# Attention output packed two head groups per 128 partitions, with the output bias moved from the projection matmul to its evacuation

A Trainium2 kernel in raw Bass, reviewed for correctness before it was run.

## The reference

~~~python
import numpy as np
import jax
import jax.numpy as jnp
def _softmax(x, axis=-1):
    return jax.nn.softmax(x, axis=axis)
def _gelu(x):
    return jax.nn.gelu(x, approximate=True)
def _silu(x):
    return jax.nn.silu(x)
def _sigmoid(x):
    return jax.nn.sigmoid(x)
def _layernorm(x, axis=-1, eps=1e-05):
    m = jnp.mean(x, axis=axis, keepdims=True)
    v = jnp.var(x, axis=axis, keepdims=True)
    return (x - m) / jnp.sqrt(v + eps)
def _scatter_add(tgt, idx, src, axis=0):
    return tgt.at[idx].add(src)
def _segment_sum(src, seg, n):
    return jax.ops.segment_sum(src, seg, n)
kernel_name = 'mk_prb_d1_jaxref_r8_8197c9'
def setup_inputs(seed: int=0):
    np.random.seed(seed)
    _w = jnp.asarray
    def _L0_attn_setup():
        import jax, jax.numpy as jnp
        import numpy as np
        D_MODEL = 256
        H = 16
        D_K = D_MODEL // H
        key = jax.random.key(seed)
        ks = jax.random.split(key, 9)
        b, n, d = (2, 256, D_MODEL)
        s = 1.0 / np.sqrt(d)
        return {'x': jax.random.normal(ks[0], (b, n, d), jnp.float32), 'Wq': jax.random.normal(ks[1], (d, d), jnp.float32) * s, 'bq': jax.random.normal(ks[2], (d,), jnp.float32) * 0.01, 'Wk': jax.random.normal(ks[3], (d, d), jnp.float32) * s, 'bk': jax.random.normal(ks[4], (d,), jnp.float32) * 0.01, 'Wv': jax.random.normal(ks[5], (d, d), jnp.float32) * s, 'bv': jax.random.normal(ks[6], (d,), jnp.float32) * 0.01, 'Wo': jax.random.normal(ks[7], (d, d), jnp.float32) * s, 'bo': jax.random.normal(ks[8], (d,), jnp.float32) * 0.01}
    _L0_attn_in = _L0_attn_setup()
    def _L0_ffn_setup():
        import jax, jax.numpy as jnp
        import numpy as np
        H = 256
        E = 16
        K = 4
        I = 176
        IS = 176 * 2
        B, S = (1, 128)
        key = jax.random.key(seed)
        ks = jax.random.split(key, 9)
        scale = 0.02
        return {'hidden_states': jax.random.normal(ks[0], (B, S, H), dtype=jnp.float32), 'gate_w': jax.random.normal(ks[1], (E, H), dtype=jnp.float32) * scale, 'w_gate': jax.random.normal(ks[2], (E, H, I), dtype=jnp.float32) * scale, 'w_up': jax.random.normal(ks[3], (E, H, I), dtype=jnp.float32) * scale, 'w_down': jax.random.normal(ks[4], (E, I, H), dtype=jnp.float32) * scale, 'sw_gate': jax.random.normal(ks[5], (H, IS), dtype=jnp.float32) * scale, 'sw_up': jax.random.normal(ks[6], (H, IS), dtype=jnp.float32) * scale, 'sw_down': jax.random.normal(ks[7], (IS, H), dtype=jnp.float32) * scale}
    _L0_ffn_in = _L0_ffn_setup()
    _d = {'L0_attn_x': _L0_attn_in['x'], 'L0_attn_Wq': _L0_attn_in['Wq'], 'L0_attn_bq': _L0_attn_in['bq'], 'L0_attn_Wk': _L0_attn_in['Wk'], 'L0_attn_bk': _L0_attn_in['bk'], 'L0_attn_Wv': _L0_attn_in['Wv'], 'L0_attn_bv': _L0_attn_in['bv'], 'L0_attn_Wo': _L0_attn_in['Wo'], 'L0_attn_bo': _L0_attn_in['bo'], 'L0_ffn_gate_w': _L0_ffn_in['gate_w'], 'L0_ffn_w_gate': _L0_ffn_in['w_gate'], 'L0_ffn_w_up': _L0_ffn_in['w_up'], 'L0_ffn_w_down': _L0_ffn_in['w_down'], 'L0_ffn_sw_gate': _L0_ffn_in['sw_gate'], 'L0_ffn_sw_up': _L0_ffn_in['sw_up'], 'L0_ffn_sw_down': _L0_ffn_in['sw_down']}
    _x0 = _d['L0_attn_x']
    _d['L0_attn_x'] = jax.random.normal(jax.random.fold_in(jax.random.key(seed), 1), (4, 1024, 256), dtype=_x0.dtype)
    del _x0
    return _d
def reference(L0_attn_x, L0_attn_Wq, L0_attn_bq, L0_attn_Wk, L0_attn_bk, L0_attn_Wv, L0_attn_bv, L0_attn_Wo, L0_attn_bo, L0_ffn_gate_w, L0_ffn_w_gate, L0_ffn_w_up, L0_ffn_w_down, L0_ffn_sw_gate, L0_ffn_sw_up, L0_ffn_sw_down):
    def _L0_attn_ref(x, Wq, bq, Wk, bk, Wv, bv, Wo, bo):
        import jax, jax.numpy as jnp
        import numpy as np
        D_MODEL = 256
        H = 16
        D_K = D_MODEL // H
        b, n, d = x.shape
        h, dk = (H, D_K)
        def split_heads(t):
            return t.reshape(b, n, h, dk).transpose(0, 2, 1, 3)
        q = split_heads(x @ Wq + bq)
        k = split_heads(x @ Wk + bk)
        v = split_heads(x @ Wv + bv)
        scores = jnp.einsum('bhqd,bhkd->bhqk', q, k) / jnp.sqrt(jnp.float32(dk))
        causal = jnp.tril(jnp.ones((n, n), dtype=bool))
        scores = jnp.where(causal[None, None], scores, -jnp.inf)
        attn = jax.nn.softmax(scores, axis=-1)
        out = jnp.einsum('bhqk,bhkd->bhqd', attn, v)
        out = out.transpose(0, 2, 1, 3).reshape(b, n, d)
        return out @ Wo + bo
    def _L0_ffn_ref(hidden_states, gate_w, w_gate, w_up, w_down, sw_gate, sw_up, sw_down):
        import jax, jax.numpy as jnp
        import numpy as np
        H = 256
        E = 16
        K = 4
        I = 176
        IS = 176 * 2
        B, S = (1, 128)
        orig_shape = hidden_states.shape
        x = hidden_states.reshape(-1, H)
        T = x.shape[0]
        logits = jnp.einsum('th,eh->te', x, gate_w)
        scores = jax.nn.softmax(logits, axis=-1)
        topk_w, topk_idx = jax.lax.top_k(scores, K)
        topk_w = topk_w / jnp.sum(topk_w, axis=-1, keepdims=True)
        combine = jnp.zeros((T, E), dtype=x.dtype)
        combine = combine.at[jnp.arange(T)[:, None], topk_idx].add(topk_w)
        g = jnp.einsum('th,ehi->tei', x, w_gate)
        u = jnp.einsum('th,ehi->tei', x, w_up)
        a = jax.nn.silu(g) * u
        a = a * combine[:, :, None]
        y = jnp.einsum('tei,eih->th', a, w_down)
        sg = x @ sw_gate
        su = x @ sw_up
        y = y + jax.nn.silu(sg) * su @ sw_down
        return y.reshape(orig_shape)
    x = L0_attn_x
    xn = _layernorm(x, axis=-1)
    x = x + _L0_attn_ref(xn, L0_attn_Wq, L0_attn_bq, L0_attn_Wk, L0_attn_bk, L0_attn_Wv, L0_attn_bv, L0_attn_Wo, L0_attn_bo) + _L0_ffn_ref(xn, L0_ffn_gate_w, L0_ffn_w_gate, L0_ffn_w_up, L0_ffn_w_down, L0_ffn_sw_gate, L0_ffn_sw_up, L0_ffn_sw_down)
    return x
_drawn_inputs = setup_inputs
def setup_inputs(seed=0):
    import zlib
    import numpy as np
    out = dict(_drawn_inputs(seed))
    spreads = {}
    factors = {'L0_attn_bq': 64.0,
     'L0_attn_bk': 64.0,
     'L0_attn_bv': 36.409,
     'L0_attn_bo': 39.848,
     'L0_ffn_gate_w': 8.0,
     'L0_ffn_w_gate': 8.0,
     'L0_ffn_w_up': 8.0,
     'L0_ffn_w_down': 7.998,
     'L0_ffn_sw_gate': 2.907,
     'L0_ffn_sw_up': 2.878,
     'L0_ffn_sw_down': 2.875,
     'L0_attn_Wq': 3.5,
     'L0_attn_Wk': 3.512,
     'L0_attn_Wv': 2.761}
    for name, (base, spread) in spreads.items():
        noise = np.random.default_rng([zlib.crc32(name.encode()), seed]).standard_normal(out[name].shape)
        drawn = base * np.exp(spread * noise) if base else spread * noise
        out[name] = jnp.asarray(drawn.astype(out[name].dtype))
    for name, factor in factors.items():
        out[name] = (out[name] * factor).astype(out[name].dtype)
    return out
~~~

## The kernel before

This version passed the check below.

Parts that the change does not touch are left out, as marked.

~~~python
from contextlib import ExitStack
import concourse.bass as bass
from concourse import mybir
F32 = mybir.dt.float32
F16 = mybir.dt.float16
BF16 = mybir.dt.bfloat16
I32 = mybir.dt.int32
U32 = mybir.dt.uint32
ALU = mybir.AluOpType
ACT = mybir.ActivationFunctionType
AX = mybir.AxisListType
P = 128
XS = 64.0
WS = 256.0
HS = 8.0
PASSES = [(0, 0), (0, 1), (1, 0)]
QS = 4.0
ONES = 1024.0
HALVES = 2
TERMS = 3
NB = 3
MASKED = -1e30
LN_EPS = 1e-5
def token_mixer_with_experts(nc, x, wq, bq, wk, bk, wv, bv, wo, bo,
                             gate_w, w_gate, w_up, w_down, sw_gate, sw_up, sw_down, out):
    B, N, D = x.shape
    T = B * N
    E, _, I = w_gate.shape
    SH = sw_gate.shape[1] // I
    EW = E + SH
    H, DK = 16, D // 16
    TOPK = 4
    HC = D // P
    IP = I // 2
    TT = T // P
    CH = 512
    NCH = T // CH
    TPC = CH // P
    HG = H // 4
    NG = B * HG
    KT = N // P
    QC = N // CH
    UT = T * TOPK // P + E
    RS = UT * P
    STK = TERMS * DK
    STM = STK + 2
    VW = 4 * (DK + 1)
# ... lines 48 to 50 left out
    xrow_d = nc.dram_tensor("xrow_d", (T + P, 2 * D), F16).ap()
    xcol_d = nc.dram_tensor("xcol_d", (TT, P, 4 * P), F16).ap()
    q_d = nc.dram_tensor("q_d", (B, HALVES, HG, 2, DK, 2, N), F16).ap()
    k_d = nc.dram_tensor("k_d", (B, HALVES, HG, 2, DK, 2, N), F16).ap()
    v_d = nc.dram_tensor("v_d", (B, HG, P, KT * VW), F32).ap()
    slot_d = nc.dram_tensor("slot_d", (RS, 2), I32).ap()
    acc_d = nc.dram_tensor("acc_d", (T + P, D), F32).ap()
    rsum_d = nc.dram_tensor("rsum_d", (2, 4, N), F32).ap()
    keep = ExitStack()
    with keep:
        def alloc(ctx):
            def sb(name, shape, dt=F32):
                return ctx.enter_context(nc.sbuf_tensor(name, shape, dt))
            def ps(name, shape, dt=F32):
                return ctx.enter_context(nc.psum_tensor(name, shape, dt))
            def sem(name):
                return ctx.enter_context(nc.semaphore(name))
            return sb, ps, sem
        sb, _, sem = alloc(keep)
        ident16 = sb("ident16", [P, P], F16)
        idh = sb("idh", [P, 2, P], BF16)
        ident = sb("ident", [P, P])
        gu_w = sb("gu_w", [P, EW, 2, HC, 2 * I], F16)
        dn_w = sb("dn_w", [IP, EW, 2, 2, D], F16)
        woP = sb("woP", [P, HG, D])
        maskq = sb("maskq", [P, 2, P], BF16)
        keepk = sb("keepk", [P, P])
        logits = sb("logits", [P, TT, E])
        entry = sb("entry", [P, TT * TOPK, 2], I32)
        slot_i = sb("slot_i", [P, TT * TOPK], I32)
        tile_e = sb("tile_e", [1, UT], I32)
        Qs = sb("Qs", [P, NB, 2, N], F16)
        Ks = sb("Ks", [P, NB, 2, N], F16)
        Vs = sb("Vs", [P, NB, KT * VW + 2 * DK])
        qk_in = [sem(f"qk_in{i}") for i in range(NB)]
        v_in = [sem(f"v_in{i}") for i in range(NB)]
        s = Kernel()
        s.x, s.wq, s.bq, s.wk, s.bk, s.wv, s.bv, s.wo = x, wq, bq, wk, bk, wv, bv, wo
        s.bo, s.gate_w, s.w_gate, s.w_up, s.w_down, s.sw_gate, s.sw_up, s.sw_down = bo, gate_w, w_gate, w_up, w_down, sw_gate, sw_up, sw_down
        s.xf, s.out, s.xrow_d, s.xcol_d, s.q_d, s.k_d, s.v_d, s.slot_d = xf, out, xrow_d, xcol_d, q_d, k_d, v_d, slot_d
        s.rsum_d, s.alloc, s.ident16, s.idh, s.ident, s.gu_w, s.dn_w, s.woP = rsum_d, alloc, ident16, idh, ident, gu_w, dn_w, woP
        s.maskq, s.keepk, s.logits, s.entry, s.slot_i, s.tile_e, s.B, s.N = maskq, keepk, logits, entry, slot_i, tile_e, B, N
        s.D, s.T, s.E, s.I, s.SH, s.EW, s.H, s.DK = D, T, E, I, SH, EW, H, DK
        s.TOPK, s.HC, s.IP, s.TT, s.CH, s.NCH, s.TPC, s.HG = TOPK, HC, IP, TT, CH, NCH, TPC, HG
        s.NG, s.KT, s.QC, s.UT, s.RS, s.STK, s.STM = NG, KT, QC, UT, RS, STK, STM
        s.VW, s.Qs, s.Ks, s.Vs, s.qk_in, s.v_in, s.acc_d = VW, Qs, Ks, Vs, qk_in, v_in, acc_d
        prepare(nc, s)
        route(nc, s)
        attention_and_experts(nc, s)
class Kernel:
    pass
def wait_apart(eng, sem, value, passed):
    eng.wait_ge(sem, value)
    eng.sem_inc(passed, 1)
def load_keys_and_queries(sp, s, g):
    b, hg, buf = g // s.HG, g % s.HG, g % NB
    for e in range(2):
        for dst, src, blocks in ((s.Ks, s.k_d, ((0, 0), (1, 1), (2, 0))), (s.Qs, s.q_d, ((0, 0), (1, 0), (2, 1)))):
            for n, a in blocks:
                r = 64 * e + n * s.DK
                sp.dma_start(dst[r:r + s.DK, buf].rearrange("r j t -> r (j t)"),
                             src[b, a, hg, e].rearrange("r j t -> r (j t)")).then_inc(s.qk_in[buf], 16)
QK_LOADS = 12
def load_values(sp, s, g):
    b, hg, buf = g // s.HG, g % s.HG, g % NB
    sp.dma_start(s.Vs[:, buf, 0:s.KT * s.VW], s.v_d[b, hg]).then_inc(s.v_in[buf], 16)
def prepare(nc, s):
    D, E, HC, H, DK, TT, TPC, CH, NCH = s.D, s.E, s.HC, s.H, s.DK, s.TT, s.TPC, s.CH, s.NCH
    I, IP, HG, SH = s.I, s.IP, s.HG, s.SH
    MO = D // P
    EPC = E // NCH
    assert EPC == SH == 2 and NCH % 2 == 0 and NCH >= 6 and s.QC == 2 and s.HG == 2 * MO
    with ExitStack() as ctx:
        sb, ps, sem = s.alloc(ctx)
# ... lines 125 to 133 left out
        X = sb("X", [P, 2, TPC, D])
        XN = sb("XN", [P, TPC, D])
        XR = sb("XR", [P, 2, TPC, 2, D], F16)
        XT = sb("XT", [P, 2, TPC, 2, HC, P], F16)
# ... lines 138 to 144 left out
        F = sb("F", [P, 2, CH])
        F2 = sb("F2", [P, 4, HALVES, CH], F16)
        V = sb("V", [P, HG * TPC * 4, DK + 1])
        Vg = V[:, :, :].rearrange("p (g j h) e -> p g j h e", g=HG, j=TPC)
        tp = [ps(f"tp{i}", [P, 2, 4 * P], F16) for i in range(2)]
        qk = [ps(f"qk{i}", [P, CH]) for i in range(2)]
        vp = [ps(f"vp{i}", [P, 2, D]) for i in range(2)]
        lg = ps("lg", [P, TPC, E])
        gt = ps("gt", [P, HC, E])
        sp_passed = sem("sp_passed"); dve_passed = sem("dve_passed")
        const_set = sem("const_set"); const_made = sem("const_made"); wo_clear = sem("wo_clear"); wo_in = sem("wo_in")
        gu_in = [sem(f"gu_in{i}") for i in range(EPC)]; hi_made = sem("hi_made"); lo_made = sem("lo_made")
        w_in = sem("w_in"); w_scaled = sem("w_scaled"); b_in = sem("b_in"); w_hi = sem("w_hi"); w_lo = sem("w_lo"); v_ones = sem("v_ones"); k_ones = sem("k_ones"); half_made = sem("half_made"); b_scaled = sem("b_scaled")
        gt_done = sem("gt_done"); gt_out = sem("gt_out")
        x_in = [sem("x_in0"), sem("x_in1")]
        stats = sem("stats"); aggr = sem("aggr"); ve_done = sem("ve_done"); rv_done = sem("rv_done")
        rstd_done = sem("rstd_done"); nw_done = sem("nw_done"); xn_done = sem("xn_done"); xhi = sem("xhi"); xlo = sem("xlo")
# ... lines 162 to 179 left out
        def _(sp):
# ... lines 181 to 183 left out
            for i, b in enumerate((s.bq, s.bk)):
                for hg in range(HG):
                    m, g = hg // 2, hg % 2
                    sp.dma_start(bqk[g * P // 2:(g + 1) * P // 2, i, m:m + 1],
                                 b.rearrange("(g j e r o) -> g e r j o", g=HG, j=2, e=2, o=1)[hg],
                                 allow_slow_non_contiguous=True).then_inc(b_in, 16)
            sp.dma_start(bvb[:, :], s.bv.rearrange("(a n) -> a n", a=1).broadcast_to([P, D])).then_inc(b_in, 16)
            sp.wait_ge(wo_clear, 1)
            for hg in range(HG):
                for h in range(4):
                    r = (4 * hg + h) * DK
                    sp.dma_start(s.woP[32 * h:32 * h + DK, hg, :], s.wo[r:r + DK, :]).then_inc(wo_in, 16)
            sp.dma_start(s.woP[DK:DK + 1, 0, :], s.bo.rearrange("(a n) -> a n", a=1)).then_inc(wo_in, 16)
            def store_rows(c, p):
                wait_apart(sp, xlo, TPC * (c + 1), sp_passed)
                sp.dma_start(s.xrow_d[bass.ds(c * CH, CH), :].rearrange("(j p) d -> p j d", p=P),
                             XR[:, p].rearrange("p j a d -> p j (a d)")).then_inc(xr_st, 16)
            def step(c, p, first, last):
                wait_apart(sp, xt_done, TPC * (c + 1), sp_passed)
                sp.dma_start(s.xcol_d[bass.ds(c * TPC, TPC)].rearrange("j p f -> p j f"),
                             XT[:, p].rearrange("p j a c t -> p j (a c t)")).then_inc(xt_st, 16)
                for i in range(4):
                    dst, m = (s.q_d, s.k_d)[i // MO], i % MO
                    b = c // 2 if isinstance(c, int) else (c - p) // 2
                    wait_apart(sp, f2_done, 4 * c + i + 1, sp_passed)
                    sp.dma_start(dst[bass.ds(b, 1), :, 2 * m:2 * m + 2, :, :, :, p * CH:(p + 1) * CH]
# ... lines 210 to 218 left out
            over_steps(sp, step)
            sp.wait_ge(wo_in, 16 * (4 * HG + 1))
            sp.wait_ge(xr_st, 16 * NCH)
            sp.wait_ge(xt_st, 16 * NCH)
# ... lines 223 to 226 left out
        def _(pool):
# ... lines 228 to 239 left out
            last = pool.memset(s.keepk[:, :], 3.0e38)
            last.then_inc(const_set, 1)
            pool.wait_ge(const_set, 1)
            for t in (s.ident16, s.ident):
                last = pool.affine_select(out=t[:, :], in_=t[:, :], compare_op=ALU.not_equal, fill=1.0, base=0,
                                          pattern=[[-1, P]], channel_multiplier=1)
            last.then_inc(const_made, 1)
            for n in range(SH):
                c = slice(n * I, (n + 1) * I)
                load_expert(n, s.sw_gate[:, c], s.sw_up[:, c], s.sw_down[c, :])
            pool.memset(V[:, :, DK:DK + 1], 1.0).then_inc(v_ones, 1)
            pool.memset(s.woP[:, :, :], 0.0).then_inc(wo_clear, 1)
            for b in range(NB):
                pool.memset(s.Vs[:, b, s.KT * s.VW:], 0.0)
            pool.memset(s.Ks[:, :, :, :], ONES).then_inc(k_ones, 1)
            pool.wait_ge(k_ones, 1)
            pool.wait_ge(const_made, 1)
            def halves(t, compare, fill, sign):
                for e in range(2):
                    part = t[64 * e:64 * e + 64]
# ... lines 260 to 267 left out
            pool.affine_select(out=s.keepk[:, :], in_=s.keepk[:, :], compare_op=ALU.is_ge, fill=0.0, base=0,
                               pattern=[[1, P]], channel_multiplier=-1).then_inc(const_made, 1)
            pool.wait_ge(const_made, 2)
            def step(c, p, first, last):
                if not last:
# ... lines 273 to 287 left out
        def _(act):
# ... lines 289 to 339 left out
            for i in range(2):
                for h in range(HC):
                    to = F[:, i, h * D:(h + 1) * D].rearrange("p (g e r j) -> p e g r j", g=HG, e=2, j=2)
                    of = w32[:, i, h].rearrange("p (g j e r) -> p e g r j", g=HG, e=2, j=2)
                    for e in range(2):
                        act.activation(to[:, e], of[:, e], ACT.Copy, scale=WS).then_inc(w_scaled, 1)
            for i in range(2):
                act.wait_ge(w_scaled, 2 * HC * (i + 1))
# ... lines 348 to 358 left out
        def _(dve):
# ... lines 360 to 362 left out
            def variances(c, p):
                dve.wait_ge(x_in[p], (c // 2 + 1) * 16 if isinstance(c, int) else (c + 2 - p) * 8)
                for j in range(TPC):
                    dve.bn_stats(st6[:, j], X[:, p, j]).then_inc(stats, 1)
# ... lines 367 to 371 left out
                dve.wait_ge(aggr, TPC * (c + 1))
                dve.tensor_scalar(re_[:, :], mv[:, :, 1], LN_EPS, None, ALU.add).then_inc(ve_done, 1)
                dve.wait_ge(ve_done, c + 1)
                dve.reciprocal(rv[:, :], re_[:, :]).then_inc(rv_done, 1)
            def normalise(c, p):
# ... lines 377 to 383 left out
                for j in range(TPC):
                    dve.tensor_scalar(XN[:, j], X[:, p, j], mv[:, j, 0:1], rfin[:, j:j + 1],
                                      ALU.subtract, ALU.mult).then_inc(xn_done, 1)
            def rows_low(c, p):
                for j in range(TPC):
# ... lines 389 to 393 left out
            def values(c, i):
# ... lines 395 to 397 left out
                for g in range(HG):
                    gc = slice(4 * g * DK, 4 * (g + 1) * DK)
                    dve.scalar_tensor_tensor(
                        out=Vg[:, g, 2 * i:2 * i + 2, :, 0:DK],
                        in0=vp[i][:, :, gc].rearrange("p j (h e) -> p j h e", h=4), scalar=1.0 / (XS * WS),
                        in1=bvb[:, gc].rearrange("p (j h e) -> p j h e", j=1, h=4).broadcast_to([P, 2, 4, DK]),
                        op0=ALU.mult, op1=ALU.add).then_inc(v_out, 1)
            def weights_low(c, n):
                (gh, gl), (dh, dl) = expert_parts(c, n)
                done = n if c is None else SH + c * EPC + n
                dve.wait_ge(hi_made, 2 * done + 1)
                dve.scalar_tensor_tensor(out=gl, in0=gu[:, n], scalar=WS, in1=gh,
                                         op0=ALU.mult, op1=ALU.subtract).then_inc(lo_made, 1)
                dve.wait_ge(hi_made, 2 * done + 2)
                dve.scalar_tensor_tensor(out=dl, in0=dn[:, n], scalar=WS, in1=dh,
                                         op0=ALU.mult, op1=ALU.subtract).then_inc(lo_made, 1)
            def step(c, p, first, last):
                if more(p, last):
# ... lines 416 to 435 left out
            dve.scalar_tensor_tensor(out=w16[:, 2, 1], in0=w32[:, 2], scalar=WS, in1=w16[:, 2, 0],
                                     op0=ALU.mult, op1=ALU.subtract).then_inc(w_lo, 1)
            dve.wait_ge(w_hi, 4)
            dve.scalar_tensor_tensor(out=g16[:, 1], in0=gT32[:, :, :], scalar=WS, in1=g16[:, 0],
                                     op0=ALU.mult, op1=ALU.subtract).then_inc(w_lo, 1)
            dve.wait_ge(b_in, 16 * (2 * HG + 2))
            dve.tensor_scalar(bqk[:, :, :], bqk[:, :, :], QS, None, ALU.mult).then_inc(b_scaled, 1)
            dve.wait_ge(v_ones, 1)
            rows_low(0, 0)
# ... lines 445 to 448 left out
        def _(pe):
# ... lines 450 to 495 left out
            pe.wait_ge(b_in, 16 * (2 * HG + 2))
            pe.wait_ge(const_made, 1)
            for c in range(HC):
                last = pe.transpose(gt[:, c], g32[:, c * P:(c + 1) * P], s.ident[0:E, 0:E])
# ... lines 500 to 503 left out
def route(nc, s):
    TT, E, TOPK, UT, RS = s.TT, s.E, s.TOPK, s.UT, s.RS
    with ExitStack() as ctx:
# ... lines 507 to 539 left out
        UC = (UT + P - 1) // P
# ... lines 541 to 594 left out
        def _(dve):
# ... lines 596 to 624 left out
            then(dve.tensor_tensor(m2[:, :, :, :], hot[:, 0:2], hot[:, 2:4], ALU.add))
            dve.tensor_tensor(chosen[:, :, :], m2[:, 0], m2[:, 1], ALU.add).then_inc(mm, 1)
            dve.wait_ge(mm, 3)
            for e in range(E):
# ... lines 629 to 659 left out
def attention_and_experts(nc, s):
    D, N, B, H, DK, HG, NG, KT, QC, CH, TT = s.D, s.N, s.B, s.H, s.DK, s.HG, s.NG, s.KT, s.QC, s.CH, s.TT
    STK, STM, VW = s.STK, s.STM, s.VW
    E, SH, I, IP, HC, UT, TOPK, T = s.E, s.SH, s.I, s.IP, s.HC, s.UT, s.TOPK, s.T
    Qs, Ks, Vs, qk_in, v_in = s.Qs, s.Ks, s.Vs, s.qk_in, s.v_in
    assert N == 2 * CH and HG == 4 and QC == 2
    with ExitStack() as ctx:
        sb, ps, sem = s.alloc(ctx)
        PB = 3
        probs = sb("probs", [P, PB, 4 * CH])
        part = sb("part", [P, 2, 2, 2, 2, KT])
        rmax = sb("rmax", [P, 2, 4 * KT])
        nm = sb("nm", [4 * KT, 2, 2, P], F16)
        oe = sb("oe", [P, QC, CH])
        sums = sb("sums", [P, 4 * N // P])
        recs = sb("recs", [P, 4 * N // P])
        rb = sb("rb", [P, QC, CH])
        OT = sb("OT", [P, HG, N])
        YA = sb("YA", [P, KT, D])
        slots = sb("slots", [P, UT, 2], I32)
        GB, AHEAD = 8, 10
        XG = sb("XG", [P, GB, 2, HC, P], F16)
        XC = sb("XC", [P, 2, 2, HC, P], F16)
        xs = sb("xs", [P, 2, D])
        th = sb("th", [P, I])
        sg = sb("sg", [P, I])
        FB = 3
        hf = sb("hf", [P, FB, I])
        h16 = sb("h16", [IP, 2, 2, 2, P], F16)
        YB = 4
        Y = sb("Y", [P, YB, D])
# ... lines 691 to 703 left out
        SLOTS = 20
        SU = TT * SH
        NV = SU + UT
        TURN, FINISH, RECIPS, OUT0 = 18, 6, 3, 6
        PROJECT_FROM = 8
# ... lines 709 to 717 left out
        MAXP = max_pieces()
        MP = len(MAXP)
        STEPS = [(q, t, max(0, t * P - q * CH)) for q in range(QC) for t in range((q + 1) * CH // P)]
        NST = len(STEPS)
        DIAG = [st for st, (q, t, _) in enumerate(STEPS) if t * P >= q * CH]
        SCP = []
# ... lines 724 to 726 left out
        LAST = [max(n for n, x in enumerate(SCP) if x[0] == st) for st in range(NST)]
# ... lines 728 to 756 left out
        LAG, SPARE = 2, 4
        FIRST, SECOND = spread_units()
# ... lines 759 to 762 left out
        HALF_AFTER = {half_after(b, h): (b, h) for b in range(B - 1) for h in range(2)}
        assert len(HALF_AFTER) == 2 * (B - 1)
        def adds_before(r):
            return r // 2 + (0 if r % 2 else 1 + sum(1 for k in HALF_AFTER if k < r))
        def adds_before_half(b, h):
            k = half_after(b, h)
            return 1 + k // 2 + 1 + sum(1 for x in HALF_AFTER if x < k)
        ALL_ADDS = (1 + UT // 2 + len(HALF_AFTER), UT // 2)
# ... lines 771 to 773 left out
        st_done = sem("st_done"); exp_done = sem("exp_done"); pv_done = sem("pv_done"); oe_done = sem("oe_done")
        sums_in = sem("sums_in"); rec_done = sem("rec_done"); rec_st = sem("rec_st"); rb_in = sem("rb_in")
        ot_done = sem("ot_done"); wo_done = sem("wo_done"); ya_done = sem("ya_done")
        scattered = sem("scattered"); sl_in = sem("sl_in")
        xg_in = [sem(f"xg_in{i}") for i in range(GB)]
        xc_in = [sem("xc_in0"), sem("xc_in1")]; xs_in = [sem("xs_in0"), sem("xs_in1")]
        xp_done = sem("xp_done"); xc_done = sem("xc_done"); gu_done = sem("gu_done"); th_done = sem("th_done")
        sg_done = sem("sg_done"); hf_done = sem("hf_done"); hT_done = sem("hT_done"); hh_done = sem("hh_done"); hl_done = sem("hl_done")
        y_done = sem("y_done"); yo_done = sem("yo_done"); added = [sem("added0"), sem("added1")]; merged = sem("merged"); cleared = sem("cleared"); masked = sem("masked")
        out_st = [sem(f"out_st{i}") for i in range(YB)]
        block = ctx.enter_context(nc.Block())
        @block.gpsimd
        def _(pool):
            pool.memset(part[:, :, 1], -3.0e38).then_inc(a_const, 1)
            pool.memset(YA[:, 0], 0.0).then_inc(a_const, 1)
            pool.wait_ge(a_const, 2)
            pool.dma_start(s.out[T:T + P, :], YA[:, 0]).then_inc(added[0], 16)
            for i in range(TT * TOPK):
                pool.indirect_dma_start(s.slot_d, bass.IndirectOffsetOnAxis(ap=s.slot_i[:, i:i + 1], axis=0),
                                        s.entry[:, i, :], None).then_inc(scattered, 16)
            pool.wait_ge(scattered, 16 * TT * TOPK)
            pool.dma_start(slots[:, :, :].rearrange("p u a -> p (u a)"),
# ... lines 796 to 803 left out
            def scatter_add(r):
                pool.wait_ge(yo_done, TT + r + 1)
                if adds_before(r):
                    pool.wait_ge(added[r % 2], 16 * adds_before(r))
                pool.indirect_dma_start((s.out, s.acc_d)[r % 2], bass.IndirectOffsetOnAxis(ap=slots[:, r, 0:1], axis=0),
                                        Y[:, r % YB], None, compute_op=ALU.add).then_inc(added[r % 2], 16)
            def add_attention(b, h, adds):
                t0 = h * KT // 2
                pool.wait_ge(ya_done, b * KT + t0 + KT // 2)
                pool.wait_ge(added[0], 16 * adds)
                row = (b * KT + t0) * P
                pool.dma_start(s.out[row:row + CH, :].rearrange("(t p) d -> p t d", p=P),
                               YA[:, t0:t0 + KT // 2], accum_op=ALU.add).then_inc(added[0], 16)
            for r in range(GB):
                gather(r)
            for i in range(YB):
                pool.wait_ge(out_st[i], 16 * TT // YB)
            pool.wait_ge(cleared, 16)
            for r in range(UT):
                if r == 0:
# ... lines 824 to 831 left out
            for c in range(2):
                pool.wait_ge(added[c], 16 * ALL_ADDS[c])
            for b in range(B):
                b = B - 1 - b
                pool.dma_start(s.out[b * N:(b + 1) * N, :], s.acc_d[b * N:(b + 1) * N, :],
                               accum_op=ALU.add, max_dma_last_dim=8192).then_inc(merged, 16)
                if b == B - 1:
                    pool.wait_ge(merged, 16)
            for h in range(2):
                add_attention(B - 1, h, ALL_ADDS[0])
            pool.wait_ge(merged, 16 * B)
            pool.wait_ge(added[0], 16 * (ALL_ADDS[0] + 2))
        @block.sync
        def _(sp):
            def send_max(g):
                sp.wait_ge(nm_done, g + 1)
                for e in range(2):
                    for a in range(2):
                        row = 64 * e + STK + a
                        sp.dma_start(Qs[row:row + 1, g % NB].rearrange("o j (t q) -> o (j t) q", q=P),
                                     nm[2 * KT * e:2 * KT * (e + 1), g % 2, a, :]).then_inc(nm_in, 16)
            def send_sums(g):
                sp.wait_ge(oe_done, QC * (g + 1))
                for h in range(4):
                    sp.dma_start(sums[32 * h:32 * h + 32, :],
                                 oe[32 * h + DK:32 * h + DK + 1].rearrange("o q (p c) -> o (q p) c", p=32 // QC))\
                        .then_inc(sums_in, 16)
            def spread_reciprocals(g):
                sp.wait_ge(rec_done, g + 1)
                sp.dma_start(s.rsum_d[g % 2].rearrange("h (p c) -> (h p) c", p=32), recs[:, :]).then_inc(rec_st, 16)
                sp.wait_ge(rec_st, 16 * (g + 1))
                for h in range(4):
                    sp.dma_start(rb[32 * h:32 * h + 32].rearrange("p q c -> p (q c)"),
                                 s.rsum_d[g % 2, h:h + 1, :].broadcast_to([32, N])).then_inc(rb_in, 16)
            def shared_columns(t):
                if t >= 2:
                    sp.wait_ge(gu_done, SH * (t - 1))
                sp.dma_start(XC[:, t % 2].rearrange("p a c t -> p (a c t)"), s.xcol_d[t]).then_inc(xc_in[t % 2], 16)
            def shared_rows(t):
                if t >= 2:
                    sp.wait_ge(yo_done, t - 1)
                sp.dma_start(xs[:, t % 2], s.xf[t * P:(t + 1) * P, :]).then_inc(xs_in[t % 2], 16)
            def store_shared(t):
                sp.wait_ge(yo_done, t + 1)
                sp.dma_start(s.out[t * P:(t + 1) * P, :], Y[:, t % YB]).then_inc(out_st[t % YB], 16)
            def after_first(v):
# ... lines 878 to 886 left out
            sp.dma_start(s.acc_d.rearrange("(t p) d -> p t d", p=P),
                         YA[:, 0:1].broadcast_to([P, TT + 1, D])).then_inc(cleared, 16)
            for t in range(2):
                shared_columns(t)
# ... lines 891 to 917 left out
        def _(pe):
# ... lines 919 to 925 left out
            def max_piece(g, m, banks, reduced):
                j, blocks = MAXP[m]
                buf = g % NB
                if m == 0:
                    pe.wait_ge(qk_in[buf], 16 * QK_LOADS * (g // NB + 1))
                    if g:
                        pe.wait_ge(nm_done, g)
# ... lines 933 to 947 left out
            def score_piece(g, n):
# ... lines 949 to 956 left out
                for i, j in enumerate(pairs):
                    for e in range(2):
                        rows = slice(64 * e, 64 * e + STM)
                        last = pe.matmul(stp[:, e, i * w:(i + 1) * w], Ks[rows, buf, j, t * P:(t + 1) * P],
                                         Qs[rows, buf, j, q * CH + q0:(q + 1) * CH], start=i == 0, stop=True,
                                         tile_position=(64 * e, 0), skip_group_check=True)
                last.then_inc(st_done, 1)
            def values(g, st):
                q, t, q0 = STEPS[st]
                w = CH - q0
                buf = g % NB
                if st == 0:
                    pe.wait_ge(v_in[buf], 16 * (g // NB + 1))
                if t == 0 and g + q:
                    pe.wait_ge(oe_done, QC * g + q)
                if st in DIAG:
                    pe.wait_ge(masked, len(DIAG) * g + DIAG.index(st) + 1)
                else:
                    pe.wait_ge(exp_done, SLOTS * g + LAST[st] + 1)
                for h in range(4):
                    o = t * VW + h * (DK + 1)
                    last = pe.matmul(pvp[32 * h:32 * h + 32, q0:CH], Vs[:, buf, o:o + 2 * DK],
                                     probs[:, st % PB, h * w:(h + 1) * w], start=t == 0,
                                     stop=t == (q + 1) * CH // P - 1, tile_position=(0, 32 * h))
                last.then_inc(pv_done, 1)
            def project_groups(bank, t, begin, end):
                for hg in range(begin, end):
                    last = pe.matmul(bank, OT[:, hg, t * P:(t + 1) * P], s.woP[:, hg, :],
                                     start=hg == 0, stop=hg == HG - 1)
                return last
            def project(b, t, youts):
                if t == 0:
                    pe.wait_ge(ot_done, QC * HG * (b + 1))
                if b * KT + t:
                    pe.wait_ge(ya_done, b * KT + t)
                pe.wait_ge(yo_done, youts)
                project_groups(wop, t, 0, HG).then_inc(wo_done, 1)
            def weights_of(t, e, *ix):
                if isinstance(e, int):
                    return t[(slice(None), e) + ix]
                return t[(slice(None), bass.ds(e, 1)) + ix].rearrange("p o i -> p (o i)")
            experts = {}
            turned_rows, turned_h = [0], [0]
# ... lines 1000 to 1043 left out
            def down(v, projected):
                begin, end = (v % SH == 0, v % SH == SH - 1) if v < SU else (True, True)
                pe.wait_ge(hl_done, v + 1)
                if begin and v:
                    pe.wait_ge(yo_done, v // SH if v < SU else TT + v - SU)
                if projected:
                    pe.wait_ge(ya_done, projected)
                e = expert_of(v)
                n = 0
                for c in range(2):
                    for a, b in PASSES:
                        last = pe.matmul(yp, h16[:, v % 2, a, c], weights_of(s.dn_w, e, b, c, slice(0, D)),
                                         start=begin and n == 0, stop=end and n == 5)
                        n += 1
                last.then_inc(y_done, 1)
                if v >= SU:
                    del experts[v - SU]
# ... lines 1061 to 1066 left out
            for g in range(NG):
                for n in range(SLOTS):
# ... lines 1069 to 1093 left out
                    for st in values_at(n):
                        values(g, st)
                    if a is not None and SU <= a + 2 < NV:
                        load_expert(a + 2 - SU)
            values(NG - 1, NST - 1)
            down(NV - 1, projected)
            pe.wait_ge(ot_done, QC * (NG - 1))
            over = [(red_done, MP * NG), None, (exp_done, SLOTS * NG), None, (hf_done, NV), (hl_done, NV),
                    (yo_done, TT + UT), (oe_done, QC * NG)]
            for t in range(KT):
                if over[t]:
                    pe.wait_ge(*over[t])
                project_groups(last_tiles[t], t, 0, HG - 1)
            for t in range(KT):
                if t % (KT // QC) == 0:
                    pe.wait_ge(ot_done, QC * (NG - 1) + t // (KT // QC) + 1)
                project_groups(last_tiles[t], t, HG - 1, HG).then_inc(wo_done, 1)
        @block.vector
        def _(dve):
            def reduce_piece(g, m, banks):
                j, blocks = MAXP[m]
                dve.wait_ge(smax_done, MP * g + m + 1)
                for t, k0, w, col in blocks:
# ... lines 1117 to 1123 left out
            def send_to_rows(g):
                p = g % 2
                dve.wait_ge(mT_done, g + 1)
                dve.tensor_scalar(nm[:, p, 0], mxp, -1.0 / ONES, None, ALU.mult).then_inc(nm_a, 1)
                dve.wait_ge(nm_a, g + 1)
                dve.scalar_tensor_tensor(out=nm[:, p, 1], in0=mxp, scalar=-1.0 / ONES, in1=nm[:, p, 0], op0=ALU.mult,
                                         op1=ALU.subtract).then_inc(nm_done, 1)
            def out_chunk(g, q):
                dve.wait_ge(pv_done, NST * g + (CH // P if q == 0 else NST))
                if g:
                    dve.wait_ge(ot_done, QC * (g - 1) + q + 1)
                dve.tensor_copy(oe[:, q], pvp[:, :]).then_inc(oe_done, 1)
            def reciprocals(g):
                dve.wait_ge(sums_in, 64 * (g + 1))
# ... lines 1138 to 1140 left out
            def normalise(g):
                b, hg = g // HG, g % HG
                dve.wait_ge(rb_in, 64 * (g + 1))
                if hg == 0 and b:
                    dve.wait_ge(wo_done, KT * b)
                for q in range(QC):
                    dve.tensor_tensor(OT[:, hg, q * CH:(q + 1) * CH], rb[:, q], oe[:, q], ALU.mult).then_inc(ot_done, 1)
            def silu_times_up(v):
                dve.wait_ge(th_done, v + 1)
                dve.scalar_tensor_tensor(out=sg[:, :], in0=th[:, :], scalar=1.0, in1=gup[:, 0:I],
                                         op0=ALU.add, op1=ALU.mult).then_inc(sg_done, 1)
                dve.wait_ge(sg_done, v + 1)
                if v >= FB:
                    dve.wait_ge(hT_done, v - FB + 1)
                dve.scalar_tensor_tensor(out=hf[:, v % FB], in0=sg[:, :], scalar=0.5 * HS / (XS * WS) ** 2,
                                         in1=gup[:, I:2 * I], op0=ALU.mult, op1=ALU.mult).then_inc(hf_done, 1)
            def low_part(v):
                dve.wait_ge(hh_done, v + 1)
                dve.tensor_tensor(h16[:, v % 2, 1].rearrange("i c t -> i (c t)"), hp,
                                  h16[:, v % 2, 0].rearrange("i c t -> i (c t)"), ALU.subtract).then_inc(hl_done, 1)
            def shared_out(t):
                dve.wait_ge(y_done, SH * (t + 1))
                dve.wait_ge(xs_in[t % 2], 16 * (t // 2 + 1))
                if t >= YB:
                    dve.wait_ge(out_st[t % YB], 16 * (t // YB))
                dve.scalar_tensor_tensor(out=Y[:, t % YB], in0=yp, scalar=1.0 / (HS * WS), in1=xs[:, t % 2],
                                         op0=ALU.mult, op1=ALU.add).then_inc(yo_done, 1)
            def attention_out(b, t):
                dve.wait_ge(wo_done, b * KT + t + 1)
                if t % (KT // 2) == 0:
                    dve.wait_ge(added[0], 16 * (adds_before_half(b - 1, t // (KT // 2)) + 1 if b else 1))
                    dve.wait_ge(cleared, 16)
                dve.tensor_copy(YA[:, t], wop).then_inc(ya_done, 1)
            def mask_probs(g, st):
                w = CH - STEPS[st][2]
                block = probs[:, st % PB, 0:4 * w].rearrange("p (h w) -> p h w", h=4)[:, :, 0:P]
                dve.wait_ge(exp_done, SLOTS * g + LAST[st] + 1)
                dve.tensor_tensor(block, block, s.keepk[:, :].rearrange("p (h k) -> p h k", h=1).broadcast_to([P, 4, P]),
                                  ALU.min).then_inc(masked, 1)
            def after_second(v):
                if 0 < v <= SU and (v - 1) % SH == SH - 1:
# ... lines 1182 to 1186 left out
            send_to_rows(0)
            for g in range(NG):
                for n in range(SLOTS):
                    a, z = FIRST.get((g, n)), SECOND.get((g, n))
# ... lines 1191 to 1215 left out
                    if n == 0 and g:
                        out_chunk(g - 1, 1)
            out_chunk(NG - 1, 1)
            reciprocals(NG - 1)
            normalise(NG - 1)
            dve.wait_ge(added[0], 16 * (adds_before_half(B - 2, 1) + 1))
            for t in range(KT):
                dve.wait_ge(wo_done, TT - KT + t + 1)
                dve.tensor_copy(YA[:, t], last_tiles[t]).then_inc(ya_done, 1)
        @block.scalar
        def _(act):
            def exps(g, n):
                st, pairs = SCP[n]
                w = CH - STEPS[st][2]
                act.wait_ge(st_done, SLOTS * g + n + 1)
# ... lines 1231 to 1233 left out
                if len(pairs) == 2:
                    to = probs[:, st % PB, 0:4 * w].rearrange("p (j e w) -> p e j w", j=2, e=2)
                    of = stp[:, :, 0:2 * w].rearrange("p e (j w) -> p e j w", j=2)
                else:
                    j = pairs[0]
                    to = probs[:, st % PB, 2 * j * w:(2 * j + 2) * w].rearrange("p (e w) -> p e w", e=2)
                    of = stp[:, :, 0:w]
                act.activation(to, of, ACT.Exp, scale=float(DK) ** -0.5 / QS ** 2).then_inc(exp_done, 1)
            def gates(v):
                act.wait_ge(gu_done, v + 1)
# ... lines 1244 to 1246 left out
            def high_part(v):
                act.wait_ge(hT_done, v + 1)
                if v >= 2:
                    act.wait_ge(y_done, v - 1)
                act.activation(h16[:, v % 2, 0].rearrange("i c t -> i (c t)"), hp, ACT.Copy).then_inc(hh_done, 1)
            def columns(r):
# ... lines 1253 to 1259 left out
            def routed_out(r):
                act.wait_ge(y_done, SU + r + 1)
                if r == 0:
                    act.wait_ge(sl_in, 16)
                if r < YB:
                    act.wait_ge(out_st[r], 16 * TT // YB)
                else:
                    act.wait_ge(added[r % 2], 16 * (adds_before(r - YB) + 1))
                weight = slots[:, :, :].bitcast(F32)[:, r, 1:2]
                act.activation(Y[:, r % YB], yp, ACT.Copy, scale=weight).then_inc(yo_done, 1)
            for g in range(NG):
                for n in range(SLOTS):
# ... lines 1272 to 1282 left out
_INS = ["L0_attn_x", "L0_attn_Wq", "L0_attn_bq", "L0_attn_Wk", "L0_attn_bk", "L0_attn_Wv", "L0_attn_bv",
        "L0_attn_Wo", "L0_attn_bo", "L0_ffn_gate_w", "L0_ffn_w_gate", "L0_ffn_w_up", "L0_ffn_w_down",
        "L0_ffn_sw_gate", "L0_ffn_sw_up", "L0_ffn_sw_down"]
def kernel(**inputs):
# ... lines 1287 to 1292 left out
    for name in _INS:
        a = _np.ascontiguousarray(inputs[name])
        arrays[name] = a
        args.append(nc.dram_tensor(name, a.shape, _mybir.dt.from_np(a.dtype), kind="ExternalInput").ap())
    b, n, d = inputs["L0_attn_x"].shape
    args.append(nc.dram_tensor("out_0", (b * n + P, d), _mybir.dt.from_np(_np.dtype("float32")),
# ... lines 1299 to 1303 left out
~~~

## The change

The output projection contracted over four half-empty head groups, because each head used 16 of its 32 partitions. The change packs an even and an odd head group into one 128-row operand: odd groups shift their `Vs` window 16 columns left, so values land in rows 16 to 31 of each quadrant and the sum in row 15. Reciprocals go into a two-slot `rb` that is zero elsewhere, so multiplying clears the unwanted rows and an add merges the pair. `OT` and `woP` halve, the projection takes two matmuls per tile instead of four, and `bo` is added from a broadcast tile while PSUM is evacuated.

~~~diff
--- before.py
+++ after.py
@@ -71,18 +71,19 @@
         idh = sb("idh", [P, 2, P], BF16)
         ident = sb("ident", [P, P])
         gu_w = sb("gu_w", [P, EW, 2, HC, 2 * I], F16)
         dn_w = sb("dn_w", [IP, EW, 2, 2, D], F16)
-        woP = sb("woP", [P, HG, D])
+        woP = sb("woP", [P, HG // 2, D])
+        bob = sb("bob", [P, D])
         maskq = sb("maskq", [P, 2, P], BF16)
         keepk = sb("keepk", [P, P])
         logits = sb("logits", [P, TT, E])
         entry = sb("entry", [P, TT * TOPK, 2], I32)
         slot_i = sb("slot_i", [P, TT * TOPK], I32)
         tile_e = sb("tile_e", [1, UT], I32)
         Qs = sb("Qs", [P, NB, 2, N], F16)
         Ks = sb("Ks", [P, NB, 2, N], F16)
-        Vs = sb("Vs", [P, NB, KT * VW + 2 * DK])
+        Vs = sb("Vs", [P, NB, DK + KT * VW + DK])
         qk_in = [sem(f"qk_in{i}") for i in range(NB)]
         v_in = [sem(f"v_in{i}") for i in range(NB)]
         s = Kernel()
         s.x, s.wq, s.bq, s.wk, s.bk, s.wv, s.bv, s.wo = x, wq, bq, wk, bk, wv, bv, wo
@@ -92,9 +93,9 @@
         s.maskq, s.keepk, s.logits, s.entry, s.slot_i, s.tile_e, s.B, s.N = maskq, keepk, logits, entry, slot_i, tile_e, B, N
         s.D, s.T, s.E, s.I, s.SH, s.EW, s.H, s.DK = D, T, E, I, SH, EW, H, DK
         s.TOPK, s.HC, s.IP, s.TT, s.CH, s.NCH, s.TPC, s.HG = TOPK, HC, IP, TT, CH, NCH, TPC, HG
         s.NG, s.KT, s.QC, s.UT, s.RS, s.STK, s.STM = NG, KT, QC, UT, RS, STK, STM
-        s.VW, s.Qs, s.Ks, s.Vs, s.qk_in, s.v_in, s.acc_d = VW, Qs, Ks, Vs, qk_in, v_in, acc_d
+        s.bob, s.VW, s.Qs, s.Ks, s.Vs, s.qk_in, s.v_in, s.acc_d = bob, VW, Qs, Ks, Vs, qk_in, v_in, acc_d
         prepare(nc, s)
         route(nc, s)
         attention_and_experts(nc, s)
 class Kernel:
@@ -112,9 +113,9 @@
                              src[b, a, hg, e].rearrange("r j t -> r (j t)")).then_inc(s.qk_in[buf], 16)
 QK_LOADS = 12
 def load_values(sp, s, g):
     b, hg, buf = g // s.HG, g % s.HG, g % NB
-    sp.dma_start(s.Vs[:, buf, 0:s.KT * s.VW], s.v_d[b, hg]).then_inc(s.v_in[buf], 16)
+    sp.dma_start(s.Vs[:, buf, s.DK:s.DK + s.KT * s.VW], s.v_d[b, hg]).then_inc(s.v_in[buf], 16)
 def prepare(nc, s):
     D, E, HC, H, DK, TT, TPC, CH, NCH = s.D, s.E, s.HC, s.H, s.DK, s.TT, s.TPC, s.CH, s.NCH
     I, IP, HG, SH = s.I, s.IP, s.HG, s.SH
     MO = D // P
@@ -151,9 +152,9 @@
         vp = [ps(f"vp{i}", [P, 2, D]) for i in range(2)]
         lg = ps("lg", [P, TPC, E])
         gt = ps("gt", [P, HC, E])
         sp_passed = sem("sp_passed"); dve_passed = sem("dve_passed")
-        const_set = sem("const_set"); const_made = sem("const_made"); wo_clear = sem("wo_clear"); wo_in = sem("wo_in")
+        const_set = sem("const_set"); const_made = sem("const_made"); wo_in = sem("wo_in")
         gu_in = [sem(f"gu_in{i}") for i in range(EPC)]; hi_made = sem("hi_made"); lo_made = sem("lo_made")
         w_in = sem("w_in"); w_scaled = sem("w_scaled"); b_in = sem("b_in"); w_hi = sem("w_hi"); w_lo = sem("w_lo"); v_ones = sem("v_ones"); k_ones = sem("k_ones"); half_made = sem("half_made"); b_scaled = sem("b_scaled")
         gt_done = sem("gt_done"); gt_out = sem("gt_out")
         x_in = [sem("x_in0"), sem("x_in1")]
@@ -187,14 +188,14 @@
                     sp.dma_start(bqk[g * P // 2:(g + 1) * P // 2, i, m:m + 1],
                                  b.rearrange("(g j e r o) -> g e r j o", g=HG, j=2, e=2, o=1)[hg],
                                  allow_slow_non_contiguous=True).then_inc(b_in, 16)
             sp.dma_start(bvb[:, :], s.bv.rearrange("(a n) -> a n", a=1).broadcast_to([P, D])).then_inc(b_in, 16)
-            sp.wait_ge(wo_clear, 1)
             for hg in range(HG):
                 for h in range(4):
                     r = (4 * hg + h) * DK
-                    sp.dma_start(s.woP[32 * h:32 * h + DK, hg, :], s.wo[r:r + DK, :]).then_inc(wo_in, 16)
-            sp.dma_start(s.woP[DK:DK + 1, 0, :], s.bo.rearrange("(a n) -> a n", a=1)).then_inc(wo_in, 16)
+                    to = 32 * h + DK * (hg % 2)
+                    sp.dma_start(s.woP[to:to + DK, hg // 2, :], s.wo[r:r + DK, :]).then_inc(wo_in, 16)
+            sp.dma_start(s.bob[:, :], s.bo.rearrange("(a n) -> a n", a=1).broadcast_to([P, D])).then_inc(wo_in, 16)
             def store_rows(c, p):
                 wait_apart(sp, xlo, TPC * (c + 1), sp_passed)
                 sp.dma_start(s.xrow_d[bass.ds(c * CH, CH), :].rearrange("(j p) d -> p j d", p=P),
                              XR[:, p].rearrange("p j a d -> p j (a d)")).then_inc(xr_st, 16)
@@ -247,11 +248,11 @@
             for n in range(SH):
                 c = slice(n * I, (n + 1) * I)
                 load_expert(n, s.sw_gate[:, c], s.sw_up[:, c], s.sw_down[c, :])
             pool.memset(V[:, :, DK:DK + 1], 1.0).then_inc(v_ones, 1)
-            pool.memset(s.woP[:, :, :], 0.0).then_inc(wo_clear, 1)
             for b in range(NB):
-                pool.memset(s.Vs[:, b, s.KT * s.VW:], 0.0)
+                pool.memset(s.Vs[:, b, 0:DK], 1.0)
+                pool.memset(s.Vs[:, b, DK + s.KT * s.VW:], 0.0)
             pool.memset(s.Ks[:, :, :, :], ONES).then_inc(k_ones, 1)
             pool.wait_ge(k_ones, 1)
             pool.wait_ge(const_made, 1)
             def halves(t, compare, fill, sign):
@@ -672,10 +673,10 @@
         nm = sb("nm", [4 * KT, 2, 2, P], F16)
         oe = sb("oe", [P, QC, CH])
         sums = sb("sums", [P, 4 * N // P])
         recs = sb("recs", [P, 4 * N // P])
-        rb = sb("rb", [P, QC, CH])
-        OT = sb("OT", [P, HG, N])
+        rb = sb("rb", [P, 2, QC, CH])
+        OT = sb("OT", [P, HG // 2, N])
         YA = sb("YA", [P, KT, D])
         slots = sb("slots", [P, UT, 2], I32)
         GB, AHEAD = 8, 10
         XG = sb("XG", [P, GB, 2, HC, P], F16)
@@ -778,15 +779,16 @@
         xg_in = [sem(f"xg_in{i}") for i in range(GB)]
         xc_in = [sem("xc_in0"), sem("xc_in1")]; xs_in = [sem("xs_in0"), sem("xs_in1")]
         xp_done = sem("xp_done"); xc_done = sem("xc_done"); gu_done = sem("gu_done"); th_done = sem("th_done")
         sg_done = sem("sg_done"); hf_done = sem("hf_done"); hT_done = sem("hT_done"); hh_done = sem("hh_done"); hl_done = sem("hl_done")
-        y_done = sem("y_done"); yo_done = sem("yo_done"); added = [sem("added0"), sem("added1")]; merged = sem("merged"); cleared = sem("cleared"); masked = sem("masked")
+        y_done = sem("y_done"); yo_done = sem("yo_done"); added = [sem("added0"), sem("added1")]; merged = sem("merged"); cleared = sem("cleared"); masked = sem("masked"); scaled = sem("scaled"); rb_clear = sem("rb_clear")
         out_st = [sem(f"out_st{i}") for i in range(YB)]
         block = ctx.enter_context(nc.Block())
         @block.gpsimd
         def _(pool):
             pool.memset(part[:, :, 1], -3.0e38).then_inc(a_const, 1)
             pool.memset(YA[:, 0], 0.0).then_inc(a_const, 1)
+            pool.memset(rb[:, :, :, :], 0.0).then_inc(rb_clear, 1)
             pool.wait_ge(a_const, 2)
             pool.dma_start(s.out[T:T + P, :], YA[:, 0]).then_inc(added[0], 16)
             for i in range(TT * TOPK):
                 pool.indirect_dma_start(s.slot_d, bass.IndirectOffsetOnAxis(ap=s.slot_i[:, i:i + 1], axis=0),
@@ -853,17 +855,19 @@
             def send_sums(g):
                 sp.wait_ge(oe_done, QC * (g + 1))
                 for h in range(4):
                     sp.dma_start(sums[32 * h:32 * h + 32, :],
-                                 oe[32 * h + DK:32 * h + DK + 1].rearrange("o q (p c) -> o (q p) c", p=32 // QC))\
+                                 oe[32 * h + DK - g % 2:32 * h + DK - g % 2 + 1].rearrange("o q (p c) -> o (q p) c", p=32 // QC))\
                         .then_inc(sums_in, 16)
             def spread_reciprocals(g):
                 sp.wait_ge(rec_done, g + 1)
                 sp.dma_start(s.rsum_d[g % 2].rearrange("h (p c) -> (h p) c", p=32), recs[:, :]).then_inc(rec_st, 16)
                 sp.wait_ge(rec_st, 16 * (g + 1))
+                sp.wait_ge(rb_clear, 1)
                 for h in range(4):
-                    sp.dma_start(rb[32 * h:32 * h + 32].rearrange("p q c -> p (q c)"),
-                                 s.rsum_d[g % 2, h:h + 1, :].broadcast_to([32, N])).then_inc(rb_in, 16)
+                    r = 32 * h + DK * (g % 2)
+                    sp.dma_start(rb[r:r + DK, g % 2].rearrange("p q c -> p (q c)"),
+                                 s.rsum_d[g % 2, h:h + 1, :].broadcast_to([DK, N])).then_inc(rb_in, 16)
             def shared_columns(t):
                 if t >= 2:
                     sp.wait_ge(gu_done, SH * (t - 1))
                 sp.dma_start(XC[:, t % 2].rearrange("p a c t -> p (a c t)"), s.xcol_d[t]).then_inc(xc_in[t % 2], 16)
@@ -973,25 +977,25 @@
                     pe.wait_ge(masked, len(DIAG) * g + DIAG.index(st) + 1)
                 else:
                     pe.wait_ge(exp_done, SLOTS * g + LAST[st] + 1)
                 for h in range(4):
-                    o = t * VW + h * (DK + 1)
+                    o = t * VW + h * (DK + 1) + (0 if g % 2 else DK)
                     last = pe.matmul(pvp[32 * h:32 * h + 32, q0:CH], Vs[:, buf, o:o + 2 * DK],
                                      probs[:, st % PB, h * w:(h + 1) * w], start=t == 0,
                                      stop=t == (q + 1) * CH // P - 1, tile_position=(0, 32 * h))
                 last.then_inc(pv_done, 1)
             def project_groups(bank, t, begin, end):
-                for hg in range(begin, end):
-                    last = pe.matmul(bank, OT[:, hg, t * P:(t + 1) * P], s.woP[:, hg, :],
-                                     start=hg == 0, stop=hg == HG - 1)
+                for x in range(begin, end):
+                    last = pe.matmul(bank, OT[:, x, t * P:(t + 1) * P], s.woP[:, x, :],
+                                     start=x == 0, stop=x == HG // 2 - 1)
                 return last
             def project(b, t, youts):
                 if t == 0:
                     pe.wait_ge(ot_done, QC * HG * (b + 1))
                 if b * KT + t:
                     pe.wait_ge(ya_done, b * KT + t)
                 pe.wait_ge(yo_done, youts)
-                project_groups(wop, t, 0, HG).then_inc(wo_done, 1)
+                project_groups(wop, t, 0, HG // 2).then_inc(wo_done, 1)
             def weights_of(t, e, *ix):
                 if isinstance(e, int):
                     return t[(slice(None), e) + ix]
                 return t[(slice(None), bass.ds(e, 1)) + ix].rearrange("p o i -> p (o i)")
@@ -1096,19 +1100,19 @@
                     if a is not None and SU <= a + 2 < NV:
                         load_expert(a + 2 - SU)
             values(NG - 1, NST - 1)
             down(NV - 1, projected)
-            pe.wait_ge(ot_done, QC * (NG - 1))
+            pe.wait_ge(ot_done, QC * (NG - 2))
             over = [(red_done, MP * NG), None, (exp_done, SLOTS * NG), None, (hf_done, NV), (hl_done, NV),
                     (yo_done, TT + UT), (oe_done, QC * NG)]
             for t in range(KT):
                 if over[t]:
                     pe.wait_ge(*over[t])
-                project_groups(last_tiles[t], t, 0, HG - 1)
+                project_groups(last_tiles[t], t, 0, HG // 2 - 1)
             for t in range(KT):
                 if t % (KT // QC) == 0:
                     pe.wait_ge(ot_done, QC * (NG - 1) + t // (KT // QC) + 1)
-                project_groups(last_tiles[t], t, HG - 1, HG).then_inc(wo_done, 1)
+                project_groups(last_tiles[t], t, HG // 2 - 1, HG // 2).then_inc(wo_done, 1)
         @block.vector
         def _(dve):
             def reduce_piece(g, m, banks):
                 j, blocks = MAXP[m]
@@ -1143,9 +1147,15 @@
                 dve.wait_ge(rb_in, 64 * (g + 1))
                 if hg == 0 and b:
                     dve.wait_ge(wo_done, KT * b)
                 for q in range(QC):
-                    dve.tensor_tensor(OT[:, hg, q * CH:(q + 1) * CH], rb[:, q], oe[:, q], ALU.mult).then_inc(ot_done, 1)
+                    to = OT[:, hg // 2, q * CH:(q + 1) * CH]
+                    if hg % 2 == 0:
+                        dve.tensor_tensor(to, rb[:, 0, q], oe[:, q], ALU.mult).then_inc(ot_done, 1)
+                    else:
+                        dve.tensor_tensor(oe[:, q], rb[:, 1, q], oe[:, q], ALU.mult).then_inc(scaled, 1)
+                        dve.wait_ge(scaled, QC * (g // 2) + q + 1)
+                        dve.tensor_tensor(to, to, oe[:, q], ALU.add).then_inc(ot_done, 1)
             def silu_times_up(v):
                 dve.wait_ge(th_done, v + 1)
                 dve.scalar_tensor_tensor(out=sg[:, :], in0=th[:, :], scalar=1.0, in1=gup[:, 0:I],
                                          op0=ALU.add, op1=ALU.mult).then_inc(sg_done, 1)
@@ -1169,9 +1179,9 @@
                 dve.wait_ge(wo_done, b * KT + t + 1)
                 if t % (KT // 2) == 0:
                     dve.wait_ge(added[0], 16 * (adds_before_half(b - 1, t // (KT // 2)) + 1 if b else 1))
                     dve.wait_ge(cleared, 16)
-                dve.tensor_copy(YA[:, t], wop).then_inc(ya_done, 1)
+                dve.tensor_tensor(YA[:, t], wop, s.bob[:, :], ALU.add).then_inc(ya_done, 1)
             def mask_probs(g, st):
                 w = CH - STEPS[st][2]
                 block = probs[:, st % PB, 0:4 * w].rearrange("p (h w) -> p h w", h=4)[:, :, 0:P]
                 dve.wait_ge(exp_done, SLOTS * g + LAST[st] + 1)
@@ -1220,9 +1230,9 @@
             normalise(NG - 1)
             dve.wait_ge(added[0], 16 * (adds_before_half(B - 2, 1) + 1))
             for t in range(KT):
                 dve.wait_ge(wo_done, TT - KT + t + 1)
-                dve.tensor_copy(YA[:, t], last_tiles[t]).then_inc(ya_done, 1)
+                dve.tensor_tensor(YA[:, t], last_tiles[t], s.bob[:, :], ALU.add).then_inc(ya_done, 1)
         @block.scalar
         def _(act):
             def exps(g, n):
                 st, pairs = SCP[n]
~~~

## The check

The check is the build for the chip, then a run in the instruction-level simulator with its race detector on. The run must end, and the outputs must be finite and agree with the reference within bounds. The ways it can end:

A. it passes
B. a data race: two accesses to the same memory (SBUF, PSUM or DRAM) that nothing orders, a PSUM bank conflict among them
C. a semaphore race: a wait that different increments can meet, or an increment or clear that is not ordered with a wait and can change what the wait sees
D. deadlock or hang: instructions wait on each other for ever, whether the build finds the cycle, the simulator stops, or the run times out
E. NaN or inf turns up in an output or on the way
F. wrong values: finite, but they differ from the reference by more than the check allows
G. a read of memory that was never written or still holds another tile's data, or an access out of bounds
H. the build refuses the kernel: no space, an operand or instruction that the hardware rules do not allow, or a check of the builder such as low-precision accumulation
I. the chip stops the program with an error

## The review, before the run

Numbers used: DK=16, VW=68, KT=8, HG=4, NG=16, QC=2.

**V window.** `Vs` is now 16 pad columns, 544 loaded columns and 16 pad columns, 576 in all as before.
- Even g starts at `t*VW + h*17 + 16`. Values fall in rows 0–15 and the sum in row 16. The last window is 543 to 575, inside 576.
- Odd g starts 16 columns earlier. Row 15 reads unpadded column `t*68 + h*17 - 1`. That is the ones column of head h-1, or of head 3 of the previous t (column 67).
- For t=0, h=0, row 15 reads pad column 15, which `pool.memset(s.Vs[:, b, 0:DK], 1.0)` sets to one.
- `send_sums` reads row `32*h + DK - g % 2`, which is 16 or 15. HG is even, so g%2 equals hg%2.
- The front memset carries no semaphore, like the old tail memset. It precedes the `k_ones` memset on Pool, in an earlier phase than the reads. The V load writes disjoint columns.

**`rb`.** Pool clears both slots. SP waits on `rb_clear` before every spread, and DVE inherits that order through `rb_in`.
- Each spread writes only `r:r + DK` of slot g%2, so the zero rows stay zero.
- Four DMAs give 64 per group, matching `64 * (g + 1)`.
- Slot reuse is ordered. `rec_done(g)` follows `out_chunk(g)`, which waited on `ot_done` for group g-1.
- Zero times the unwanted rows of `oe` is zero, since those rows are finite: masked probabilities times initialised V, ones or pad.

**`oe` scaled in place (odd g).** The DMA reading its sum row finishes before `sums_in`, then `rec_done`, `rec_st` and `rb_in`, on which `normalise` waits.
- The multiply increments `scaled`. The wait `QC*(g//2)+q+1` gives 1, 2 for g=1 and 3, 4 for g=3, matching the increments.
- The final add carries `ot_done`, so `out_chunk(g+1, q)` cannot overwrite `oe` early.

**`OT`.** The odd add reads what the even group wrote. `out_chunk(g, q)` already waited for `QC*(g-1)+q+1`, which covers that write.
- `ot_done` still rises QC per group, so `QC * HG * (b + 1)` in `project` holds.
- Overwriting for the next batch is guarded by `wo_done` at hg==0, before either half is written.

**Tail.** x=0 of the last batch holds g=12 and 13, complete at `ot_done` 28 = `QC*(NG-2)`. x=1 waits for 31 or 32, which covers the matching 512-column chunk.
- Each accumulation gets one start (x=0) and one stop (x=1).
- The bank waits in `over` are unchanged. The weaker wait still includes group 12's normalisation, which needed all 24 earlier projections. `down(NV - 1, projected)` also keeps its `ya_done` wait.

**`woP` and `bob`.** `to = 32*h + DK*(hg%2)` covers all 128 partitions of both halves, so dropping the clear leaves no unwritten row. Row `32h+16(hg%2)+e` pairs with Wo row `(4hg+h)*16+e`, the same as in `OT`.
- There are 17 loads against `16 * (4 * HG + 1)`.
- The old bias row is gone. `bob` is added once in `attention_out` and once in the last-batch evacuation, so each tile gets it once.

**Build rules.** The new evacuation adds have one PSUM and one SBUF input, within the Trainium skill's PSUM page limit of one PSUM tensor input per VectorE instruction. Only DMAs start at partitions 15 or 16; engine operands keep their old starts. In bytes per partition, `OT` drops 8 KiB, `rb` gains 4, `woP` drops 2 and `bob` takes 1. One semaphore goes in `prepare` and two are added in attention.

**Deadlock.** The `rb` memset depends on nothing later. `scaled` is met by the preceding DVE instruction.

**Numerics.** Everything stays fp32. The bias no longer passes through sum times reciprocal.

The place deserving least trust is the odd path of `normalise`, where `oe` and `OT` are both updated in place. Every ordering there closes on a quoted wait. A residual risk is an unseen line that still assumes the old layout.

Chances: A 93%, B 2%, C 0.5%, D 0.5%, E 0.5%, F 2%, G 0.5%, H 0.8%, I 0.2%.

Forecast: A

## The result

The version passed the check. It also gave the right result on a Trainium2 chip.

## Which parts matter

Each of these was run through the same check:

- the change without its part at lines 116 to 196 (from `sp.dma_start(s.Vs[:, buf, 0:s.KT * s.VW], s.v_d[b, hg]).then_inc(s.v_i`) of the kernel before: was refused by the build ("IndexError: index 2 for dimension 1 is out of range [0, 2) for [128, 2, 256]. Note bass does not support negative indexing. /   line 1310, in kernel: token_mixer_with_experts(nc, *args) /   line 98, in token_mixer_with_experts: prepare(nc, s)")
- the change without its part at lines 1110 to 1224 (from `project_groups(last_tiles[t], t, HG - 1, HG).then_inc(wo_done, 1)`) of the kernel before: was refused by the build ("IndexError: index 3 for dimension 1 is out of range [0, 2) for [128, 2, 1024]. Note bass does not support negative indexing. /   line 100, in token_mixer_with_experts: attention_and_experts(nc, s) /   line 921, in attention_and_experts: @block.tensor")

## Why

The change holds because each old protection it removes has a stated replacement, and each new in-place step has a semaphore.

**The row layout agrees in four places.** With DK=16 and VW=68, V column k sits at `Vs` column 16+k.
- An even group starts at `t * VW + h * (DK + 1) + DK`, so values take rows 0–15 and the sum row 16.
- An odd group starts 16 columns earlier, so values take rows 16–31 and the sum row 15.
- `send_sums` reads row `DK - g % 2`, `spread_reciprocals` writes `DK * (g % 2)`, and `woP` is loaded at `DK * (hg % 2)`. HG=4 is even, so g%2 and hg%2 agree.

For t=0, h=0 of an odd group, row 15 comes from the pad, which `pool.memset(s.Vs[:, b, 0:DK], 1.0)` fills. A zero there would give head 0 a sum of zero for the first 128 queries, which see only t=0, and so an infinite reciprocal (not run).

**Unwanted rows.** Previously zero rows of `woP` removed them. Now `woP` is full, and the zeros of `rb` remove them before the merge. `pool.memset(rb[:, :, :, :], 0.0)` is ordered by `sp.wait_ge(rb_clear, 1)`, and each parity writes only its own rows of its own slot. With one slot for both parities, the other group's reciprocals would keep its unwanted rows alive and spoil the sum (not run).

**In-place scaling.** SP's read of the sum row of `oe` completes before `sums_in`, and `normalise` waits on `rb_in`, which follows from it. The multiply then increments `scaled`, and `QC * (g // 2) + q + 1` asks for 1, 2 at g=1 and 3, 4 at g=3. The wait matters: the Trainium skill's page "VectorE: DVE Perf Modes" says one Vector op following another does not make its read of the first one's result safe. In an odd group only the final add, not the multiply, increments `ot_done`, so `out_chunk` of the next group cannot overwrite `oe` too early.

**The merge into `OT`.** The even group's write is covered by `dve.wait_ge(ot_done, QC * (g - 1) + q + 1)` in the odd group's `out_chunk`. Each group still gives two increments. The wait at `hg == 0` for `KT * b` projections covers both halves of `OT`.

**Tail.** x=0 needs groups 12 and 13, which is `QC * (NG - 2)` = 28. Keeping 30 would also cover both groups but waits for group 14 too (not run). The 28 is also reached by another path: `values` of group 15 makes PE wait for `oe_done` 30, and `out_chunk(14, 1)` had waited for `ot_done` 28. x=1 waits for 31 or 32.

**Bias.** The old row `woP[DK:DK + 1, 0, :]` relied on sum times reciprocal being one. That row now carries data, so `bo` comes from `bob`, added once on each of the two evacuation paths. Leaving one path as `tensor_copy` would drop the bias from the tiles that path evacuates (not run).

The two runs with a part left out stop in the build, with index 2 on `[128, 2, 256]` and index 3 on `[128, 2, 1024]`. They show that the halved `woP` and `OT` need the matching loads and matmul loops. They do not test the pad of ones, `rb_clear`, `scaled` or the tail count one by one. Nothing shown measures whether the kernel became faster.

## On a chip

A pass in the simulator leaves timing on silicon open, above all for the odd group's multiply and add on VectorE. Here the result reports a correct run on a Trainium2 chip, and the skill's "VectorE: DVE Perf Modes" page supports the wait on `scaled` as the line that makes that pair safe. Whether every possible timing was met in that run is not shown.

## The review in hindsight

The forecast was right. Two steps decided it: the column arithmetic for both window parities, down to the pad column that supplies row 15 at t=0, h=0, and the counts 1, 2 and 3, 4 on `scaled` set against the increments. It also saw that zeros had moved from `woP` to `rb`, and checked that all 128 rows of `woP` are now loaded.

One closing was thinner than the rest. The front memset of `Vs` was accepted because it "precedes the `k_ones` memset on Pool, in an earlier phase than the reads". Program order on Pool is not by itself a completion signal, and the phase boundary was taken from the code's structure without a quoted line. The outcome does not contradict it, and the old tail pad rested on the same order.

The review named the odd path of `normalise` as least trusted. That was a fair choice: two buffers are updated there in place by consecutive instructions of one engine.

## What to carry to other kernels

When a change packs two operands into rows that used to be zero padding, find what now removes the unwanted rows and check that it is cleared before its first use and never dirtied by the other half. Compute the shifted window at both ends, for every position that reaches a pad; here that is only the first window of odd groups and the last of even groups. When a result is updated in place on VectorE, look for a semaphore between the two instructions, because program order alone does not make the read safe. When the number of groups per matmul changes, recompute every tail wait from the groups that each accumulation step really reads.
